# A change to a kernel

A Trainium2 kernel in Tile for eight cores. Each change is traced through the code before it is run; then its result is given, and at the end why.

## The inputs

From the reference program:

~~~python
kernel_name = 'mk_conv_seq_d1_conv_nchw384_a830e4'
def setup_float32(seed: int = 0):
    np.random.seed(seed)
    _w = jnp.asarray
    def _rec_inputs():
        import jax
        import jax.numpy as jnp
        _gk = jax.random.key(0)
        x = -0.0005058 + 1 * jax.random.normal(jax.random.fold_in(_gk, 1), (4, 384, 48, 48), jnp.float32)
        return x
    x = _rec_inputs()
    def _L0_conv_setup():
        import jax, jax.numpy as jnp
        import numpy as np
        from jax import lax
        DIM = 384
        NUM_HEADS = 8
        HEAD_DIM = DIM // NUM_HEADS
        KS = 7
        LN_EPS = 1e-06
        BN_EPS = 1e-05
        def _layernorm(t, g, b):
            mu = jnp.mean(t, axis=-1, keepdims=True)
            var = jnp.mean(jnp.square(t - mu), axis=-1, keepdims=True)
            return (t - mu) * lax.rsqrt(var + LN_EPS) * g + b
        key = jax.random.key(0)
        ks = jax.random.split(key, 8)
        B, C, H, W = (4, DIM, 48, 48)
        x = jax.random.normal(ks[0], (B, C, H, W), dtype=jnp.float32)
        conv_w = jax.random.normal(ks[1], (C, 1, KS, KS), dtype=jnp.float32) * (1.0 / KS)
        bn_gamma = jnp.ones((C,), jnp.float32)
        bn_beta = jnp.zeros((C,), jnp.float32)
        bn_mean = jnp.zeros((C,), jnp.float32)
        bn_var = jnp.ones((C,), jnp.float32)
        ln_gamma = jnp.ones((C,), jnp.float32)
        ln_beta = jnp.zeros((C,), jnp.float32)
        qkv_w = jax.random.normal(ks[2], (3 * C, C), dtype=jnp.float32) * C ** (-0.5)
        qkv_b = jnp.zeros((3 * C,), jnp.float32)
        proj_w = jax.random.normal(ks[3], (C, C), dtype=jnp.float32) * C ** (-0.5)
        proj_b = jnp.zeros((C,), jnp.float32)
        return dict(x=x, conv_w=conv_w, bn_gamma=bn_gamma, bn_beta=bn_beta, bn_mean=bn_mean, bn_var=bn_var, ln_gamma=ln_gamma, ln_beta=ln_beta, qkv_w=qkv_w, qkv_b=qkv_b, proj_w=proj_w, proj_b=proj_b)
    _L0_conv_all = _L0_conv_setup()
    _L0_conv_in = {k: v for k, v in _L0_conv_all.items() if k in ('conv_w', 'bn_gamma', 'bn_beta', 'bn_mean', 'bn_var', 'ln_gamma', 'ln_beta', 'qkv_w', 'qkv_b', 'proj_w', 'proj_b', )}
    del _L0_conv_all
    return {
        "x": x,
        "L0_conv_conv_w": _L0_conv_in["conv_w"],
        "L0_conv_bn_gamma": _L0_conv_in["bn_gamma"],
        "L0_conv_bn_beta": _L0_conv_in["bn_beta"],
        "L0_conv_bn_mean": _L0_conv_in["bn_mean"],
        "L0_conv_bn_var": _L0_conv_in["bn_var"],
        "L0_conv_ln_gamma": _L0_conv_in["ln_gamma"],
        "L0_conv_ln_beta": _L0_conv_in["ln_beta"],
        "L0_conv_qkv_w": _L0_conv_in["qkv_w"],
        "L0_conv_qkv_b": _L0_conv_in["qkv_b"],
        "L0_conv_proj_w": _L0_conv_in["proj_w"],
        "L0_conv_proj_b": _L0_conv_in["proj_b"],
    }
def setup_inputs():
    return {k: jnp.asarray(v).astype(jnp.bfloat16) for k, v in setup_float32(0).items()}
~~~

## The kernel

This version passes the check below.

~~~python
from contextlib import ExitStack
from concourse import mybir, masks, bass
from concourse.libnrt import PhysicalAddress, get_dma_mask_from_physical, logical_to_physical_core_id
F32 = mybir.dt.float32
BF = mybir.dt.bfloat16
AF = mybir.ActivationFunctionType
OP = mybir.AluOpType
ET = mybir.EngineType
PSUM = bass.MemoryType.PSUM
B, C, H, W = 4, 384, 48, 48
N = H * W
HALF = N // 2
CHUNKS = [(0, 256), (256, 256), (512, 256), (768, 256), (1024, 128)]
RCS = [(0, 6), (6, 5), (11, 5), (16, 6), (22, 2)]
NKB = N // 128
XR = 34
KW = 1152
SCALE = 48 ** -0.5
L_LO, L_HI = 1e-9, 1e16
L_CLIP = (1e-10, 1e18)
def input_shard_spec():
    return {"x": (("core_a", "core_b"), None, None, None)}
def phys_of(arm, logical):
    return PhysicalAddress.from_phys(logical_to_physical_core_id(logical, arm.pa.node_id, trn_type="TRN2"))
def mask_of(src, dst):
    return get_dma_mask_from_physical(src.phys, dst.phys)
def bcast(ap, axis, n):
    return ap.unsqueeze(axis).to_broadcast([*ap.shape[:axis], n, *ap.shape[axis:]])
class Fill:
    def __init__(self, gen):
        self.gen, self.ready, self.done, self.cost = gen, 0, False, None
    def peek(self, now):
        while not self.done and self.cost is None and self.ready <= now:
            self._next(now)
        return self.cost
    def _next(self, now):
        try:
            v = next(self.gen)
        except StopIteration:
            self.done = True
            return
        if isinstance(v, tuple):
            self.ready = now + v[1]
        else:
            self.cost = v
    def step(self, now):
        c, self.cost = self.cost, None
        self._next(now)
        return abs(c or 0)
    def finish(self):
        while not self.done:
            self.cost = None
            self._next(-100)
def kernel(tc, ins, outs):
    nc = tc.nc
    x = ins["x"]
    out = outs[0]
    pid = nc.partition_id()
    half = pid % 2
    es = ExitStack()
    cp = es.enter_context(tc.tile_pool(name="const", bufs=1))
    wp = es.enter_context(tc.tile_pool(name="work", bufs=2))
    w1p = es.enter_context(tc.tile_pool(name="work1", bufs=1))
    w3p = es.enter_context(tc.tile_pool(name="work3", bufs=3))
    pp = es.enter_context(tc.tile_pool(name="pt", bufs=6))
    def ct(shape, dt, name):
        return cp.tile(shape, dt, name=name)
    nc.scalar.preload_act_table_set("natural_log_exp_and_others")
    KV = ct([128, 2, 4, 2 * KW], BF, "KV")
    recv2 = nc.dram_tensor("recvb", [8, 3, 128, HALF], BF)
    mdr = nc.dram_tensor("mdr", [2, 72, 128], BF)
    flg = ct([128, 8, 2], BF, "flg")
    recv = [nc.dram_tensor("recv%d" % c, [8, 3, 128, n], BF) for c, (n0, n) in enumerate(CHUNKS)]
    man = es.enter_context(ExitStack())
    man.enter_context(tc.manual_schedule(engines={ET.PE, ET.Activation, ET.DVE, ET.Pool, ET.SP}))
    xs = x[0].rearrange("c h w -> c (h w)")
    xt = xs.rearrange("(t p) n -> p t n", p=128)
    x4src = xs.rearrange("(g p) n -> p g n", p=32)
    w4 = ct([128, 12, 35], BF, "w4")
    nc.gpsimd.memset(w4[96:128, :, 28:35], 0.0)
    xo = ct([128, 3, HALF], BF, "xo")
    X4 = ct([128, 12, XR, W], BF, "X4")
    qw = ct([96, 12, C], BF, "qw")
    qws = ins["L0_conv_qkv_w"].rearrange("(s p) c -> p s c", p=96)
    vecs = ct([128, 3, 8], BF, "vecs")
    qkb = ct([128, 8], BF, "qkb")
    vb = ct([128, 384], BF, "vb")
    pw = ct([128, 3, 8, 64], BF, "pw")
    nc.vector.memset(X4[:, :, 3:6, :].rearrange("p g r w -> p g (r w)"), 0.0)
    def x4_load(eng, j, r0, nr):
        dst_r = (1 - half) * 3 + (3 - j + r0)
        eng.dma_start(
            out=X4[32 * j:32 * j + 32, :, :, :].rearrange("p g r w -> p g (r w)")[:, :, bass.ds(dst_r * W, nr * W)],
            in_=x4src[:, :, bass.ds(half * (21 * W) + r0 * W, nr * W)])
    cwa = ins["L0_conv_conv_w"].rearrange("(g p) o a b -> p g (o a b)", p=32)
    for j in range(4):
        nk = 35 if j < 3 else 28
        nc.scalar.dma_start(out=w4[32 * j:32 * j + 32, :, 0:nk], in_=cwa[:, :, 7 * j:7 * j + nk])
    VECS = ["L0_conv_ln_gamma", "L0_conv_ln_beta", "L0_conv_bn_gamma", "L0_conv_bn_beta", "L0_conv_bn_mean", "L0_conv_bn_var",
            "L0_conv_proj_b"]
    for i, nme in enumerate(VECS[:6]):
        (nc.scalar if i < 3 else nc.gpsimd).dma_start(out=vecs[:, :, i:i + 1], in_=ins[nme].rearrange("(t p o) -> p t o", p=128, o=1))
    for j in range(4):
        x4_load(nc.sync, j, 0, 10 + j)
    nc.scalar.dma_start(out=qw[:, 4:8], in_=qws[:, 4:8])
    for k in range(3):
        nc.sync.dma_start(out=xo[:, :, 384 * k:384 * k + 384], in_=xt[:, :, bass.ds(half * HALF + 384 * k, 384)])
    nc.sync.dma_start(out=qw[:, 8:12], in_=qws[:, 8:12])
    for j in range(4):
        x4_load(nc.sync, j, 10 + j, 5)
    nc.sync.dma_start(out=qw[:, 0:4], in_=qws[:, 0:4])
    nc.vector.memset(qkb[:], 0.0)
    for e in range(2):
        nc.vector.memset(qkb[64 * e + 32:64 * e + 64, 4:8], 1.0)
    ident = ct([128, 128], BF, "ident")
    masks.make_identity(nc, ident[:])
    nc.gpsimd.memset(pw[:, :, :, 0:1].rearrange("p a b c -> p (a b) c"), 0.0)
    nc.gpsimd.memset(pw[:, :, :, 49:64].rearrange("p a b c -> p (a b) c"), 0.0)
    qb = ins["L0_conv_qkv_b"]
    for i, nme in enumerate(VECS[6:]):
        nc.gpsimd.dma_start(out=vecs[:, :, i + 6:i + 7], in_=ins[nme].rearrange("(t p o) -> p t o", p=128, o=1))
    for e in range(2):
        nc.gpsimd.dma_start(out=qkb[64 * e:64 * e + 48, :].unsqueeze(2),
                            in_=qb[0:768].rearrange("(s e p o) -> e p s o", e=2, p=48, o=1)[e])
    nc.gpsimd.dma_start(out=vb[:], in_=qb[768:1152].unsqueeze(0).to_broadcast([128, 384]))
    nc.gpsimd.memset(X4[:, :, 27:31, :].rearrange("p g r w -> p g (r w)"), 0.0)
    for j in range(4):
        x4_load(nc.sync, j, 15 + j, 12 - j)
    for k in range(3):
        nc.sync.dma_start(
            out=pw[:, k, :, 1:49],
            in_=ins["L0_conv_proj_w"][128 * k:128 * k + 128].rearrange("p (h d) -> p h d", d=48))
    cc = es.enter_context(tc.collective(replica_groups=[list(range(8))],
                                        shared_outs=[KV[:, 1], flg[:], recv2[:]] + [t[:] for t in recv],
                                        sems=6 + len(CHUNKS)))
    ones = ct([128, 512], BF, "ones")
    nc.vector.memset(ones[:], 1.0)
    m32 = ct([128, 32], BF, "m32")
    with nc.allow_low_precision(reason="sum of zeros and a one"):
        nc.vector.tensor_reduce(m32[:], ident[:].rearrange("p (j m) -> p m j", j=4), mybir.AxisListType.X, OP.add)
    D = ct([128, 12, 14, 32], BF, "D")
    for t in range(3):
        eng = nc.vector
        for a in range(2):
            eng.tensor_tensor(
                D[:, 4 * t:4 * t + 4, 7 * a:7 * a + 7, :],
                w4[:, 4 * t:4 * t + 4, 28 * a:28 * a + 7].unsqueeze(3).to_broadcast([128, 4, 7, 32]),
                m32[:].unsqueeze(1).unsqueeze(1).to_broadcast([128, 4, 7, 32]), OP.mult)
    wqk = ct([128, 3, 8, 128], BF, "wqk")
    nc.vector.memset(wqk[:].rearrange("p t s (e d) -> p (t s e) d", e=2)[:, :, 48:64], 0.0)
    wv = ct([128, 3, C], BF, "wv")
    Vown = KV[:, 0, :, KW:].rearrange("p a (k m) -> p a k m", m=64)
    nc.gpsimd.memset(Vown[:, :, :, 49:64], 0.0)
    nc.gpsimd.memset(Vown[:, :, :, 0:1], 1.0)
    e2 = ct([64, 128], BF, "e2")
    nc.vector.memset(e2[:], 0.0)
    nc.vector.memset(e2[0:1, 0:64], 1.0)
    nc.vector.memset(e2[32:33, 64:128], 1.0)
    lts = [ct([64, 256], F32, "lt%d" % i) for i in range(2)]
    rcs = [ct([64, 256], BF, "rc%d" % i) for i in range(2)]
    for i in range(2):
        nc.vector.memset(lts[i][:], 1.0)
        nc.vector.memset(rcs[i][:], 0.0)
    offs = ct([64, 256], F32, "offs")
    nc.gpsimd.memset(offs[:], 0.0)
    fl = ct([128, 2], BF, "fl")
    nc.gpsimd.memset(fl[:], 0.0)
    epsln = ct([128, 1], F32, "epsln")
    nc.vector.memset(epsln[:], 1e-6)
    epsbn = ct([128, 1], F32, "epsbn")
    nc.vector.memset(epsbn[:], 1e-5)
    SEL = [(0, 0), (0, 1), (1, 1), (1, 2), (2, 2), (2, 3)]
    sel = ct([128, 6, 128], BF, "sel")
    nc.gpsimd.memset(sel[:], 0.0)
    for i, (t, p) in enumerate(SEL):
        for e in range(2):
            c0 = max(96 * p + 48 * e, 128 * t)
            c1 = min(96 * p + 48 * e + 48, 128 * t + 128)
            if c1 > c0:
                m0 = 64 * e + c0 - (96 * p + 48 * e)
                nc.gpsimd.tensor_copy(sel[:, i, m0:m0 + c1 - c0], ident[:, c0 - 128 * t:c1 - 128 * t])
    vf = ct([128, 3, 8], F32, "vf")
    inv = ct([128, 3], F32, "inv")
    shf = ct([128, 3], F32, "shf")
    qkbf = ct([128, 8], F32, "qkbf")
    def vec_setup():
        nc.vector.tensor_copy(vf[:, :, 0:7], vecs[:, :, 0:7])
        nc.scalar.activation(inv[:], vf[:, :, 5], AF.Ln, bias=epsbn[:])
        nc.scalar.activation(inv[:], inv[:], AF.Exp, scale=-0.5)
        nc.vector.tensor_mul(inv[:], inv[:], vf[:, :, 2])
        nc.vector.tensor_mul(shf[:], inv[:], vf[:, :, 4])
        nc.vector.tensor_sub(shf[:], vf[:, :, 3], shf[:])
        nc.vector.tensor_copy(qkbf[:], qkb[:])
    xn = ct([128, 3, HALF], BF, "xn")
    QT = ct([128, 4, HALF], BF, "QT")
    lcv = ct([128, 3, HALF], BF, "lcv")
    lq = ct([128, 3, HALF], BF, "lq")
    wpT = ct([128, 4, C], BF, "wpT")
    on = ct([128, 4, HALF], BF, "on")
    ysb = [ct([128, 3, n], BF, "ysb%d" % c) for c, (n0, n) in enumerate(CHUNKS)]
    MM = 0.513
    class LN:
        def __init__(self, px, src, dst, n):
            self.px, self.src, self.dst, self.n = px, src, dst, n
        def mean(self, act):
            n = self.n
            ps = self.px([128, 512], F32)
            for t in range(3):
                nc.tensor.matmul(ps[:, 0:n], ones[:, 0:128], self.src[:, t, :], start=(t == 0), stop=(t == 2))
            self.ms = wp.tile([128, 384], BF, name="ms")
            if act:
                nc.scalar.activation(self.ms[:, 0:n], ps[:, 0:n], AF.Identity, scale=1.0 / C)
            else:
                nc.vector.tensor_scalar(self.ms[:, 0:n], ps[:, 0:n], 1.0 / C, None, OP.mult)
        def sub(self):
            n = self.n
            xc = w3p.tile([128, 3, 384], BF, name="xc")
            self.xc = xc[:, :, 0:n]
            nc.vector.tensor_tensor(self.xc, self.src, bcast(self.ms[:, 0:n], 1, 3), OP.subtract)
        def sq(self, eng):
            sq = wp.tile([128, 3, 384], BF, name="sq")
            self.s2 = sq[:, :, 0:self.n]
            if eng is nc.scalar:
                nc.scalar.activation(self.s2, self.xc, AF.Square)
            else:
                eng.tensor_tensor(self.s2, self.xc, self.xc, OP.mult)
        def var(self):
            n = self.n
            self.pv = self.px([128, 512], F32)
            for t in range(3):
                nc.tensor.matmul(self.pv[:, 0:n], ones[:, 0:128], self.s2[:, t, :], start=(t == 0), stop=(t == 2))
        def rstd(self):
            n = self.n
            lnv = w1p.tile([128, 384], F32, name="ln")
            nc.scalar.activation(lnv[:, 0:n], self.pv[:, 0:n], AF.Ln, scale=1.0 / C, bias=epsln[:])
            self.rs = wp.tile([128, 384], BF, name="rs")
            nc.scalar.activation(self.rs[:, 0:n], lnv[:, 0:n], AF.Exp, scale=-0.5)
        def mul(self):
            nc.vector.tensor_tensor(self.xc, self.xc, bcast(self.rs[:, 0:self.n], 1, 3), OP.mult)
        def aff(self, t, eng):
            if eng is nc.scalar:
                nc.scalar.activation(self.dst[:, t, :], self.xc[:, t, :], AF.Identity, scale=vf[:, t, 0:1], bias=vf[:, t, 1:2])
            else:
                eng.tensor_scalar(self.dst[:, t, :], self.xc[:, t, :], vf[:, t, 0:1], vf[:, t, 1:2], OP.mult, OP.add)
    def ln_gen(px, src, dst, n):
        yield -3 * n * MM
        ln = LN(px, src, dst, n)
        ln.mean(False)
        ln.sub()
        ln.sq(nc.vector)
        yield ("wait", 4)
        yield -3 * n * MM
        ln.px = pX
        ln.var()
        hold[0] = True
        yield ("wait", 1)
        ln.rstd()
        hold[0] = False
        yield ("wait", 0)
        ln.mul()
        for t in range(3):
            ln.aff(t, nc.vector)
    drain = [False]
    hold = [False]
    def pX(shape, dt):
        tl = psX.tile([128, 512], F32, name="px")
        return tl
    def k_gen(px, p, act):
        for k in range(3):
            yield -3 * 384 * MM
            ps = px([128, 512], F32)
            for t in range(3):
                nc.tensor.matmul(ps[:, 0:384], wqk[:, t, 4 + p, :], xn[:, t, 384 * k:384 * k + 384], start=(t == 0), stop=(t == 2))
            dst = KV[:, 0, p, 384 * k:384 * k + 384]
            if act or drain[0]:
                nc.scalar.activation(dst, ps[:, 0:384], AF.Identity, bias=qkbf[:, 4 + p:5 + p])
            else:
                nc.vector.tensor_scalar(dst, ps[:, 0:384], qkbf[:, 4 + p:5 + p], None, OP.add)
    def v_gen(px, p2):
        for kb0 in range(0, 9, 2):
            nb = min(2, 9 - kb0)
            yield -nb * 3 * 192 * MM
            ps = px([128, 512], F32)
            for b in range(nb):
                kb = kb0 + b
                for t in range(3):
                    nc.tensor.matmul(ps[:, 192 * b:192 * b + 192], xn[:, t, 128 * kb:128 * kb + 128],
                                     wv[:, t, 192 * p2:192 * p2 + 192], start=(t == 0), stop=(t == 2))
            for a in range(2):
                dst = KV[:, 0, 2 * p2 + a, KW + 128 * kb0:KW + 128 * (kb0 + nb)]
                v0 = 192 * p2 + 96 * a
                nc.vector.tensor_tensor(
                    dst.rearrange("p (b e m) -> p b e m", e=2, m=64)[:, :, :, 1:49],
                    ps[:, 0:192 * nb].rearrange("p (b a e d) -> p b a e d", a=2, e=2, d=48)[:, :, a],
                    bcast(vb[:, v0:v0 + 96].rearrange("p (e d) -> p e d", e=2), 1, nb), OP.add)
    ORDER = [(a, 3) for a in range(2)] + [(a, k) for a in range(2) for k in (0, 1, 2, 4, 5, 6)]
    conv_open = [False, False]
    def conv_gen(cx, r, t, before_evac=None):
        while conv_open[1]:
            yield ("wait", 1)
        conv_open[1] = True
        r0, nr = RCS[r]
        yield nr * W * 0.515
        conv_open[0] = True
        ps = cx([128, 512], F32)[:, 0:nr * W].rearrange("p (a b) -> p a b", a=nr)
        for s, (a, kx) in enumerate(ORDER):
            if s:
                yield nr * W * 0.515
            w0 = max(0, 3 - kx)
            w1 = min(W, W + 3 - kx)
            for i in range(4):
                g = 4 * t + i
                rr = 3 + r0 + 4 * a
                nc.tensor.matmul(ps[32 * i:32 * i + 32, :, w0:w1], D[:, g, 7 * a + kx, :],
                                 X4[:, g, rr:rr + nr, w0 + kx - 3:w1 + kx - 3],
                                 start=(s == 0), stop=(s == 13), tile_position=(0, 32 * i))
        if before_evac:
            before_evac()
        nc.vector.tensor_scalar(lcv[:, t, W * r0:W * (r0 + nr)], ps.rearrange("p a b -> p (a b)"),
                                inv[:, t:t + 1], shf[:, t:t + 1], OP.mult, OP.add)
        conv_open[0] = conv_open[1] = False
    def q_one(px, r, p, act):
        n0, n = W * RCS[r][0], W * RCS[r][1]
        ps = px([128, 512], F32)
        mm = [(wqk[:, t, p, :], xn[:, t, n0:n0 + n]) for t in range(3)]
        mm += [(sel[:, i, :], lq[:, t, n0:n0 + n]) for i, (t, pp_) in enumerate(SEL) if pp_ == p]
        for i, (l, rr) in enumerate(mm):
            nc.tensor.matmul(ps[:, 0:n], l, rr, start=(i == 0), stop=(i == len(mm) - 1))
        if act or drain[0]:
            nc.scalar.activation(QT[:, p, n0:n0 + n], ps[:, 0:n], AF.Identity, bias=qkbf[:, p:p + 1])
        else:
            nc.vector.tensor_scalar(QT[:, p, n0:n0 + n], ps[:, 0:n], qkbf[:, p:p + 1], None, OP.add)
    def rc_gen(cx, px, r):
        n0, n = W * RCS[r][0], W * RCS[r][1]
        for t in range(1 if r == 1 else 0, 3):
            yield from conv_gen(cx, r, t)
            yield ("wait", 1)
        yield from ln_gen(px, lcv[:, :, n0:n0 + n], lq[:, :, n0:n0 + n], n)
        yield ("wait", 3)
        for p in range(4):
            yield -(4 if p in (0, 3) else 5) * n * MM
            q_one(px, r, p, False)
    def emit_kv_send(p):
        for arm in tc.SwitchCoreId([ET.Pool], n=128):
            dst = phys_of(arm, arm.logical ^ 1)
            cc.remote_dma(KV[:, 1, p], KV[:, 0, p], remote_sem=cc.sems[p], pid=dst.pnc, routing_id=dst.rid,
                          dma_engine_mask=mask_of(arm.pa, dst))
        cc.wait_inc(cc.sems[p], 16, acquire=[KV[:, 1, p]])
    def run(*gens):
        for g in gens:
            for v in g:
                pass
    def part(g):
        for v in g:
            if isinstance(v, tuple):
                return
    with tc.tile_pool(name="psP", bufs=8, space=PSUM) as psP:
        def px0(shape, dt):
            tl = psP.tile([128, 512], F32, name="pp")
            return tl
        def w_tr(s, act):
            pt = px0(None, None)
            pv = pt[:].bitcast(BF)[:, 0:288].rearrange("p (t m) -> p t m", t=3)
            for t in range(3):
                nc.tensor.transpose(pv[:, t, :], qw[:, s, 128 * t:128 * t + 128], ident[0:96, 0:96])
            if s < 8:
                dst = wqk[:, :, s, :].rearrange("p t (e d) -> p t e d", e=2)[:, :, :, 0:48]
                srcv = pv.rearrange("p t (e d) -> p t e d", e=2)
            else:
                dst = wv[:, :, 96 * (s - 8):96 * (s - 8) + 96]
                srcv = pv
            if act:
                nc.scalar.copy(dst, srcv)
            else:
                nc.vector.tensor_copy(dst, srcv)
        warm = px0(None, None)
        for i in range(9):
            nc.tensor.matmul(warm[:], ones[:, 0:128], ones[:], start=True, stop=True)
        n_l = W * RCS[0][1]
        L = [LN(px0, xo[:, :, 384 * k:384 * k + 384], xn[:, :, 384 * k:384 * k + 384], 384) for k in range(3)]
        LL = LN(px0, lcv[:, :, 0:n_l], lq[:, :, 0:n_l], n_l)
        V, S, P = nc.vector, nc.scalar, nc.gpsimd
        for s in (4, 5, 6, 7):
            w_tr(s, True)
        for i in range(5):
            nc.tensor.matmul(warm[:], ones[:, 0:128], ones[:], start=True, stop=True)
        run(conv_gen(px0, 0, 0, vec_setup))
        L[0].mean(True)
        L[0].sub()
        L[0].sq(V)
        run(conv_gen(px0, 0, 1))
        L[1].mean(True)
        L[2].mean(True)
        L[1].sub()
        L[1].sq(S)
        L[2].sub()
        L[2].sq(P)
        run(conv_gen(px0, 0, 2))
        L[0].var()
        L[0].rstd()
        w_tr(8, True)
        LL.mean(True)
        L[0].mul()
        L[0].aff(0, V)
        L[0].aff(1, S)
        L[0].aff(2, P)
        LL.sub()
        LL.sq(V)
        L[1].var()
        L[1].rstd()
        w_tr(9, True)
        w_tr(0, True)
        L[2].var()
        L[2].rstd()
        L[1].mul()
        L[1].aff(0, V)
        c1 = conv_gen(px0, 1, 0)
        for i in range(7):
            next(c1)
        LL.var()
        LL.rstd()
        L[1].aff(1, S)
        L[1].aff(2, P)
        kg = k_gen(px0, 0, True)
        next(kg)
        next(kg)
        run(c1)
        LL.mul()
        LL.aff(0, V)
        LL.aff(1, S)
        LL.aff(2, V)
        L[2].mul()
        L[2].aff(0, V)
        L[2].aff(1, S)
        L[2].aff(2, P)
        next(kg)
        vg = v_gen(px0, 0)
        for i in range(4):
            next(vg)
        q_one(px0, 0, 0, True)
        run(kg)
        run(vg)
        emit_kv_send(0)
        for s in (1, 2, 3):
            w_tr(s, True)
        for s in (10, 11):
            w_tr(s, False)
    man.close()
    psS = es.enter_context(tc.tile_pool(name="psS", bufs=2, space=PSUM))
    psO = es.enter_context(tc.tile_pool(name="psO", bufs=1, space=PSUM))
    psX = es.enter_context(tc.tile_pool(name="psX", bufs=1, space=PSUM))
    psC = es.enter_context(tc.tile_pool(name="psC", bufs=1, space=PSUM))
    od = out.rearrange("b (t p) h w -> b p t (h w)", p=128)
    ob4 = out.rearrange("b c h w -> b c (h w)")
    flip = [0]
    def px(shape, dt):
        flip[0] ^= 1
        return pX(shape, dt) if conv_open[0] or flip[0] else cx(shape, dt)
    def cx(shape, dt):
        tl = psC.tile([128, 512], F32, name="cx")
        return tl
    def q0_gen(p):
        yield -(4 if p in (0, 3) else 5) * W * RCS[0][1] * MM
        q_one(px, 0, p, False)
    def wp_gen():
        for k in range(3):
            yield -4 * 128 * MM
            pt = px([128, 512], F32)
            pv = pt[:].bitcast(BF)[:, 0:512].rearrange("p (a m) -> p a m", a=4)
            for p in range(4):
                nc.tensor.transpose(pv[:, p, :], pw[:, k, 2 * p:2 * p + 2, :].rearrange("p a b -> p (a b)"), ident[:])
            nc.vector.tensor_copy(wpT[:, :, 128 * k:128 * k + 128], pv)
    def emit_gather(c):
        n0, n = CHUNKS[c]
        for arm in tc.SwitchCoreId([ET.Pool, ET.SP], n=128):
            r = arm.logical % 8
            if r:
                dst = phys_of(arm, arm.logical - r)
                cc.remote_dma(recv[c][r].rearrange("t p n -> p t n"), ysb[c][:], remote_sem=cc.sems[4 + c], pid=dst.pnc, routing_id=dst.rid,
                              dma_engine_mask=mask_of(arm.pa, dst))
            else:
                total = 0
                for q in range(1, 8):
                    total += bin(mask_of(phys_of(arm, arm.logical + q), arm.pa)).count("1")
                nc.sync.dma_start(out=od[0][:, :, n0:n0 + n], in_=ysb[c][:])
                cc.wait_inc(cc.sems[4 + c], total, acquire=[recv[c][:]])
                rv = recv[c][:].rearrange("(b f) t p n -> f b (t p) n", f=2)
                for f in (1, 0):
                    b0 = 1 - f
                    nc.sync.dma_start(out=ob4[b0:4][:, :, f * HALF + n0:f * HALF + n0 + n], in_=rv[f][b0:4])
    PASSES = [(c, p) for c in range(len(CHUNKS)) for p in range(4)]
    groups = []
    for (c, p) in PASSES:
        per = 512 // CHUNKS[c][1]
        gl = [list(range(i, min(i + per, NKB))) for i in range(0, NKB, per)]
        for gi, kl in enumerate(gl):
            groups.append((c, p, kl, gi == 0, gi == len(gl) - 1))
    def emit_S(g, rows=48):
        c, p, kl, first, last = groups[g]
        n0, n = CHUNKS[c]
        ps = psS.tile([128, 2, 512], F32, name="ps")
        for k, kb in enumerate(kl):
            for ch in range(2):
                for e in range(2):
                    k0 = (kb % 9) * 128 + 64 * ch
                    nc.tensor.matmul(ps[64 * ch:64 * ch + 64, e, k * n:k * n + n],
                                     KV[64 * e:64 * e + rows, kb // 9, p, k0:k0 + 64],
                                     QT[64 * e:64 * e + rows, p, n0:n0 + n], start=True, stop=True)
        return ps
    def emit_exp(g, ps):
        c, p, kl, first, last = groups[g]
        n = CHUNKS[c][1] * len(kl)
        pt = pp.tile([128, 2, 512], BF, name="pt")
        nc.scalar.activation(pt[:, :, 0:n], ps[:, :, 0:n], AF.Exp, scale=SCALE)
        return pt
    def emit_PV(g, pt, po):
        c, p, kl, first, last = groups[g]
        n = CHUNKS[c][1]
        for k, kb in enumerate(kl):
            for rh in range(2):
                for e in range(2):
                    v0 = KW + (kb % 9) * 128 + 64 * e
                    nc.tensor.matmul(po[64 * e:64 * e + 64, rh, 0:n],
                                     KV[64 * rh:64 * rh + 64, kb // 9, p, v0:v0 + 64],
                                     pt[64 * rh:64 * rh + 64, e, k * n:k * n + n],
                                     start=(first and k == 0), stop=(last and k == len(kl) - 1))
    norms = {c: [] for c in range(len(CHUNKS))}
    def norm_gen(c, p, po, guard=True):
        n0, n = CHUNKS[c]
        lt, rc = lts[p % 2], rcs[p % 2]
        oa = wp.tile([128, 256], F32, name="oa")
        nc.vector.tensor_copy(oa[:, 0:n], po[:, 0, 0:n])
        ob = wp.tile([128, 256], F32, name="ob")
        nc.vector.tensor_tensor(ob[:, 0:n], oa[:, 0:n], po[:, 1, 0:n], OP.add)
        for e in range(2):
            nc.vector.tensor_scalar(lt[32 * e:32 * e + 1, 0:n], ob[64 * e:64 * e + 1, 0:n], *L_CLIP, OP.max, OP.min)
        if guard:
            off = offs[0:33, 0:n]
            clip = wp.tile([33, 256], F32, name="clip")[:, 0:n]
            nc.gpsimd.tensor_scalar(clip, lt[0:33, 0:n], L_LO, L_HI, OP.max, OP.min)
            nc.gpsimd.tensor_tensor(clip, clip, lt[0:33, 0:n], OP.subtract)
            nc.gpsimd.tensor_tensor(clip, clip, clip, OP.mult)
            nc.gpsimd.tensor_tensor(off, off, clip, OP.add)
        with nc.allow_low_precision(reason="1/l rounded to bf16"):
            for q in range(0, n, 64):
                nc.vector.reciprocal(rc[0:33, q:q + 64], lt[0:33, q:q + 64])
        yield ("wait", 6 if n == 256 else 3)
        while hold[0]:
            yield ("wait", 1)
        pb = px([128, 512], F32)
        for e in range(2):
            nc.tensor.matmul(pb[64 * e:64 * e + 64, 0:n], e2[:, 64 * e:64 * e + 64], rc[:, 0:n], start=True, stop=True)
        nc.vector.tensor_tensor(on[:, p, n0:n0 + n], ob[:, 0:n], pb[:, 0:n], OP.mult)
    def emit_flags():
        fm = ct([64, 1], F32, "fm")
        nc.vector.tensor_reduce(fm[:], offs[:], mybir.AxisListType.X, OP.max)
        nc.vector.tensor_scalar(fm[:], fm[:], 0.0, None, OP.is_equal)
        nc.vector.tensor_scalar(fl[0:64, 0:1], fm[:], -1.0, 1.0, OP.mult, OP.add)
        cc.remote_dma_broadcast_einops(flg[:], fl[:], remote_sem=cc.sems[4 + len(CHUNKS)], repeat="R p f -> S p R f")
        cc.wait_inc(cc.sems[4 + len(CHUNKS)], 16, acquire=[flg[:]])
    def proj_gen(c):
        n0, n = CHUNKS[c]
        while not all(f.done for f in norms[c]):
            yield ("wait", 1)
        for k in range(3):
            yield -4 * n * MM
            ps = px([128, 512], F32)
            for p in range(4):
                nc.tensor.matmul(ps[:, 0:n], wpT[:, p, 128 * k:128 * k + 128], on[:, p, n0:n0 + n], start=(p == 0), stop=(p == 3))
            nc.vector.scalar_tensor_tensor(ysb[c][:, k, :], ps[:, 0:n], vf[:, k, 6:7], xo[:, k, n0:n0 + n], OP.add, OP.add)
            if k == 2:
                if c == len(CHUNKS) - 1:
                    emit_flags()
                emit_gather(c)
    def kv_gen(p):
        yield from k_gen(px, p, False)
        while not v23.done and p > 1:
            yield ("wait", 1)
        emit_kv_send(p)
    v23 = Fill(v_gen(px, 1))
    fills = [
        ((0, 1), Fill(kv_gen(1))),
        ((0, 1), Fill(q0_gen(1))),
        ((0, 2), v23),
        ((0, 2), Fill(kv_gen(2))),
        ((0, 2), Fill(q0_gen(2))),
        ((0, 3), Fill(kv_gen(3))),
        ((0, 3), Fill(q0_gen(3))),
        ((1, 0), Fill(wp_gen())),
        ((1, 0), Fill(rc_gen(cx, px, 1))),
        ((2, 0), Fill(rc_gen(cx, px, 2))),
        ((3, 0), Fill(rc_gen(cx, px, 3))),
        ((4, 0), Fill(rc_gen(cx, px, 4))),
    ]
    post = []
    TARGET = 950.0
    with tc.manual_schedule(engines={ET.PE, ET.Activation}):
        G = len(groups)
        pts = {}
        po = None
        pv_next = 0
        def do_pv(upto):
            nonlocal pv_next, po
            while pv_next <= upto:
                c, p, kl, first, last = groups[pv_next]
                if first:
                    po = psO.tile([128, 2, 512], F32, name="po")
                emit_PV(pv_next, pts.pop(pv_next), po)
                if last:
                    f = Fill(norm_gen(c, p, po))
                    f.peek(clk)
                    post.append(f)
                    norms[c].append(f)
                    if p == 3:
                        fills.insert(0, (None, Fill(proj_gen(c))))
                pv_next += 1
        def burst(budget, only=None):
            used, banks, moved = 0.0, 0, True
            for k, f in fills:
                f.peek(clk)
            while moved:
                moved = False
                for k, f in list(fills):
                    c = f.peek(clk)
                    if f.done:
                        fills.remove((k, f))
                        continue
                    if c is None or used + abs(c) > budget:
                        continue
                    if c < 0:
                        if hold[0] or banks >= (1 if conv_open[0] else 2):
                            continue
                        banks += 1
                    used += f.step(clk)
                    moved = True
            return used
        def need(g):
            if g >= G or not groups[g][3]:
                return
            nonlocal clk
            key = groups[g][:2]
            drain[0] = True
            while True:
                mine = [(k, f) for k, f in fills if k is not None and k <= key]
                if not mine:
                    break
                moved = False
                for k, f in mine:
                    c = f.peek(clk)
                    if c is not None and not (c < 0 and hold[0]):
                        f.step(clk)
                        moved = True
                        if c < 0 and conv_open[0]:
                            for k2, f2 in fills:
                                for i in range(4):
                                    if (f2.peek(clk) or 0) > 0:
                                        f2.step(clk)
                    if f.done:
                        fills.remove((k, f))
                        moved = True
                if not moved:
                    burst(450)
                    clk += 1
            drain[0] = False
        now = clk = 0
        need(0)
        pss = {0: emit_S(0)}
        j = 0
        for now in range(G):
            clk += 1
            if groups[now][3]:
                j = 0
            pts[now] = emit_exp(now, pss.pop(now))
            if now + 1 < G and groups[now + 1][3] and any(k is not None and k <= groups[now + 1][:2] for k, f in fills):
                do_pv(now - 1)
            need(now + 1)
            if now + 1 < G:
                pss[now + 1] = emit_S(now + 1)
            for f in list(post):
                f.peek(clk)
                if f.done:
                    post.remove(f)
            if j % 3 != 1 or not burst(TARGET):
                if pv_next <= now - 1:
                    do_pv(now - 1)
            j += 1
        now = G
        do_pv(G - 1)
        for f in post:
            f.finish()
        for k, f in fills:
            f.finish()
    red = ct([128, 1], BF, "red")
    with nc.allow_low_precision(reason="small whole numbers"):
        nc.vector.tensor_reduce(red[:], flg[:].rearrange("p r f -> p (r f)"), mybir.AxisListType.X, OP.add)
    pf = pX(None, None)
    nc.tensor.matmul(pf[0:1, 0:1], red[:], ones[:, 0:1], start=True, stop=True)
    bad = ct([1, 1], mybir.dt.int32, "bad")
    nc.vector.tensor_copy(bad[:], pf[0:1, 0:1])
    badr = nc.values_load(bad[:], min_val=0, max_val=1024)
    with tc.If(badr > 0):
        mq = wp.tile([128, 72], F32, name="mq", bufs=1)
        for p in range(4):
            for e in range(2):
                for qb in range(9):
                    m3 = wp.tile([128, 3], F32, name="m3")
                    for k in range(3):
                        ps = psS.tile([128, 2, 512], F32, name="ps")
                        for i in range(2):
                            kk = 2 * k + i
                            nc.tensor.matmul(ps[:, i, 0:384], QT[64 * e:64 * e + 48, p, 128 * qb:128 * qb + 128],
                                             KV[64 * e:64 * e + 48, kk // 3, p, 384 * (kk % 3):384 * (kk % 3) + 384],
                                             start=True, stop=True)
                        nc.vector.tensor_reduce(m3[:, k:k + 1], ps[:, :, 0:384], mybir.AxisListType.XY, OP.max)
                    u = (2 * p + e) * 9 + qb
                    nc.vector.tensor_reduce(mq[:, u:u + 1], m3[:], mybir.AxisListType.X, OP.max)
        mh = wp.tile([128, 2, 72], BF, name="mh", bufs=1)
        mhT = wp.tile([72, 2, 128], BF, name="mhT", bufs=1)
        nc.vector.tensor_scalar(mh[:, 0], mq[:], -1.0, None, OP.mult)
        nc.vector.scalar_tensor_tensor(mh[:, 1], mq[:], -1.0, mh[:, 0], OP.mult, OP.subtract)
        for i in range(2):
            pt = pX(None, None)[0:72, 0:64].bitcast(BF)
            nc.tensor.transpose(pt, mh[:, i], ident[:])
            nc.vector.tensor_copy(mhT[:, i], pt)
            nc.sync.dma_start(out=mdr[i], in_=mhT[:, i])
            for u in range(8):
                r = 64 * (u % 2) + 48 + i
                nc.sync.dma_start(out=QT[r:r + 1, u // 2, :],
                                  in_=mdr[i, 9 * u:9 * u + 9].rearrange("a b -> (a b)").unsqueeze(0))
        for g, (c, p, kl, first, last) in enumerate(groups):
            if first:
                po = psO.tile([128, 2, 512], F32, name="po")
            emit_PV(g, emit_exp(g, emit_S(g, 50)), po)
            if last:
                for v in norm_gen(c, p, po, False):
                    pass
                n0, n = CHUNKS[c]
                for k in range(3 if p == 3 else 0):
                    ps = pX(None, None)
                    for q in range(4):
                        nc.tensor.matmul(ps[:, 0:n], wpT[:, q, 128 * k:128 * k + 128], on[:, q, n0:n0 + n], start=(q == 0), stop=(q == 3))
                    nc.vector.scalar_tensor_tensor(xn[:, k, n0:n0 + n], ps[:, 0:n], vf[:, k, 6:7], xo[:, k, n0:n0 + n], OP.add, OP.add)
        for arm in tc.SwitchCoreId([ET.Pool, ET.SP], n=128):
            r = arm.logical % 8
            sem = cc.sems[5 + len(CHUNKS)]
            if r:
                dst = phys_of(arm, arm.logical - r)
                cc.remote_dma(recv2[r].rearrange("t p n -> p t n"), xn[:], remote_sem=sem, pid=dst.pnc, routing_id=dst.rid,
                              dma_engine_mask=mask_of(arm.pa, dst))
            else:
                total = 0
                for q in range(1, 8):
                    total += bin(mask_of(phys_of(arm, arm.logical + q), arm.pa)).count("1")
                nc.sync.dma_start(out=od[0][:, :, 0:HALF], in_=xn[:])
                cc.wait_inc(sem, total, acquire=[recv2[:]])
                rv = recv2[:].rearrange("(b f) t p n -> f b (t p) n", f=2)
                for f in (1, 0):
                    nc.sync.dma_start(out=ob4[1 - f:4][:, :, f * HALF:f * HALF + HALF], in_=rv[f][1 - f:4])
    es.close()
~~~

## The check

Each version is built for the chip and then run in the instruction-level simulator with its race detector on. The run must end, and the outputs must be finite and agree with the reference within bounds. A version can fail by a data race, a semaphore race, a deadlock, NaN or inf, wrong values, a read of memory that it has not written, or a refusal by the build. The simulator fills memory that was never written with NaN and refuses most reads of bytes that still belong to an earlier tile. Tile gives a tile its slot at its first write; tiles of one tag take their slots in the order in which the code first writes them, while other ready work may be reordered; a deadlock over slots is found when the kernel is built.

## Change 1, to the kernel above

~~~diff
--- before.py
+++ after.py
@@ -152,16 +152,11 @@
     Vown = KV[:, 0, :, KW:].rearrange("p a (k m) -> p a k m", m=64)
     nc.gpsimd.memset(Vown[:, :, :, 49:64], 0.0)
     nc.gpsimd.memset(Vown[:, :, :, 0:1], 1.0)
-    e2 = ct([64, 128], BF, "e2")
+    e2 = ct([128, 2], BF, "e2")
     nc.vector.memset(e2[:], 0.0)
-    nc.vector.memset(e2[0:1, 0:64], 1.0)
-    nc.vector.memset(e2[32:33, 64:128], 1.0)
-    lts = [ct([64, 256], F32, "lt%d" % i) for i in range(2)]
-    rcs = [ct([64, 256], BF, "rc%d" % i) for i in range(2)]
-    for i in range(2):
-        nc.vector.memset(lts[i][:], 1.0)
-        nc.vector.memset(rcs[i][:], 0.0)
-    offs = ct([64, 256], F32, "offs")
+    nc.vector.memset(e2[0:1, 0:1], 1.0)
+    nc.vector.memset(e2[64:65, 1:2], 1.0)
+    offs = ct([128, 4], F32, "offs")
     nc.gpsimd.memset(offs[:], 0.0)
     fl = ct([128, 2], BF, "fl")
     nc.gpsimd.memset(fl[:], 0.0)
@@ -527,35 +522,41 @@
     norms = {c: [] for c in range(len(CHUNKS))}
     def norm_gen(c, p, po, guard=True):
         n0, n = CHUNKS[c]
-        lt, rc = lts[p % 2], rcs[p % 2]
+        nh = n // 64
         oa = wp.tile([128, 256], F32, name="oa")
         nc.vector.tensor_copy(oa[:, 0:n], po[:, 0, 0:n])
-        ob = wp.tile([128, 256], F32, name="ob")
+        ob = w3p.tile([128, 256], BF, name="ob")
         nc.vector.tensor_tensor(ob[:, 0:n], oa[:, 0:n], po[:, 1, 0:n], OP.add)
-        for e in range(2):
-            nc.vector.tensor_scalar(lt[32 * e:32 * e + 1, 0:n], ob[64 * e:64 * e + 1, 0:n], *L_CLIP, OP.max, OP.min)
+        yield ("wait", 2)
+        while hold[0]:
+            yield ("wait", 1)
+        lp = px([128, 512], F32)
+        for h in range(n // 128):
+            nc.tensor.matmul(lp[:, 2 * h:2 * h + 2], ob[:, 128 * h:128 * h + 128], e2[:], start=True, stop=True)
+        lt = w3p.tile([128, 4], F32, name="lt")[:, 0:nh]
+        nc.vector.tensor_scalar(lt, lp[:, 0:nh], *L_CLIP, OP.max, OP.min)
+        rc = w3p.tile([128, 4], BF, name="rc")
+        with nc.allow_low_precision(reason="1/l rounded to bf16"):
+            nc.vector.reciprocal(rc[:, 0:nh], lt)
         if guard:
-            off = offs[0:33, 0:n]
-            clip = wp.tile([33, 256], F32, name="clip")[:, 0:n]
-            nc.gpsimd.tensor_scalar(clip, lt[0:33, 0:n], L_LO, L_HI, OP.max, OP.min)
-            nc.gpsimd.tensor_tensor(clip, clip, lt[0:33, 0:n], OP.subtract)
+            off = offs[:, 0:nh]
+            clip = wp.tile([128, 4], F32, name="clip")[:, 0:nh]
+            nc.gpsimd.tensor_scalar(clip, lt, L_LO, L_HI, OP.max, OP.min)
+            nc.gpsimd.tensor_tensor(clip, clip, lt, OP.subtract)
             nc.gpsimd.tensor_tensor(clip, clip, clip, OP.mult)
             nc.gpsimd.tensor_tensor(off, off, clip, OP.add)
-        with nc.allow_low_precision(reason="1/l rounded to bf16"):
-            for q in range(0, n, 64):
-                nc.vector.reciprocal(rc[0:33, q:q + 64], lt[0:33, q:q + 64])
-        yield ("wait", 6 if n == 256 else 3)
+        yield ("wait", 2)
         while hold[0]:
             yield ("wait", 1)
         pb = px([128, 512], F32)
-        for e in range(2):
-            nc.tensor.matmul(pb[64 * e:64 * e + 64, 0:n], e2[:, 64 * e:64 * e + 64], rc[:, 0:n], start=True, stop=True)
+        for h in range(n // 128):
+            nc.tensor.matmul(pb[:, 128 * h:128 * h + 128], bcast(rc[:, 2 * h:2 * h + 2], 2, 64), ident[:], start=True, stop=True)
         nc.vector.tensor_tensor(on[:, p, n0:n0 + n], ob[:, 0:n], pb[:, 0:n], OP.mult)
     def emit_flags():
-        fm = ct([64, 1], F32, "fm")
+        fm = ct([128, 1], F32, "fm")
         nc.vector.tensor_reduce(fm[:], offs[:], mybir.AxisListType.X, OP.max)
         nc.vector.tensor_scalar(fm[:], fm[:], 0.0, None, OP.is_equal)
-        nc.vector.tensor_scalar(fl[0:64, 0:1], fm[:], -1.0, 1.0, OP.mult, OP.add)
+        nc.vector.tensor_scalar(fl[:, 0:1], fm[:], -1.0, 1.0, OP.mult, OP.add)
         cc.remote_dma_broadcast_einops(flg[:], fl[:], remote_sem=cc.sems[4 + len(CHUNKS)], repeat="R p f -> S p R f")
         cc.wait_inc(cc.sems[4 + len(CHUNKS)], 16, acquire=[flg[:]])
     def proj_gen(c):
@@ -676,7 +677,7 @@
             need(now + 1)
             if now + 1 < G:
                 pss[now + 1] = emit_S(now + 1)
-            for f in list(post):
+            for f in list(post) if j % 3 == 1 else ():
                 f.peek(clk)
                 if f.done:
                     post.remove(f)
~~~

### Trace

1. The diff, hunk by hunk.
- Hunk 1: `e2` goes from [64,128] to [128,2] with ones at (0,0) and (64,1). `lts` and `rcs` (fixed buffers) are removed. `offs` goes from [64,256] to [128,4].
- Hunk 2: in `norm_gen`, `ob` becomes BF in `w3p` (three slots). A PSUM tile `lp` from `px` and the `w3p` tiles `lt` and `rc` are new, and `clip` shrinks. The matmuls into `pb` use a broadcast `rc` as stationary and `ident` as moving. There are two waits of 2 where there was one of 6 or 3.
- Hunk 2 also: in `emit_flags`, `fm` is [128,1] and `fl[:, 0:1]` is written on all rows.
- Hunk 3: `post` is peeked only when `j % 3 == 1`.

2. Are any removed names still read? `lts` and `rcs` were read only in `norm_gen`, which now makes its own `lt` and `rc`. `e2` is read only in the new `lp` matmul, and `offs` in `norm_gen` and `emit_flags`. No stale reader remains.

3. Is the first matmul right? `ob[:, 128*h:128*h+128]` is stationary with K=128 and M=128, and `e2[:]` is moving with two columns. By the Trainium skill's TensorE page a matmul is lhsT.T @ rhs, so `lp[m, 2h+e]` = sum over k of `ob[k,128h+m]*e2[k,e]` = `ob[64e,128h+m]`. Row 64e is the denominator, because `Vown[:, :, :, 0:1]` is set to 1.0 and `emit_PV` puts head e at `po[64*e:64*e+64]`. The other 126 rows meet zeros, so they must be finite. Columns 49:64 of V are memset to 0, and columns 1:49 are written by `v_gen` or arrive from the peer. All of `e2` is memset before the two ones, which start at partitions 0 and 64. The product is sound, and both operands are BF.

4. Does the second `start=True` in `lp` lose the first result? For n=256, h=0 writes columns 0:2 and h=1 writes 2:4 of one bank. The PSUM page says `first_mm` clears bits and not data, and neither group accumulates further. The values at 0:2 stay. The same holds for `pb`, columns 0:128 and 128:256.

5. Are all columns read also written? For n=256, `nh` = 4: `lp[:, 0:4]` is written by two matmuls, `lt` is four wide, and `rc[:, 0:4]` is full. For n=128, `nh` = 2: one matmul, `lp[:, 0:2]`, `rc[:, 0:2]`, and the `pb` loop takes h=0 only. No unwritten column of `rc` is read. `offs` columns 2:4 always have their memset.

6. Is the `pb` matmul right? `bcast(rc[:, 2*h:2*h+2], 2, 64)` has shape [128, 2, 64] with step 0 in the last dim, so stationary column m = 64e+d holds `rc[:, 2h+e]`. With `ident` moving, `pb[64e+d, 128h+q]` = `rc[q, 2h+e]` = 1/l for head e, query 128h+q. That is the factor `on` needs, and `ob` sits in the same rows.

7. Is that operand legal? Dim 0 steps one row over 128 partitions, and later dims are element steps with counts 2 and 64, total 128 columns. The SBUF page describes an operand as a start and step/num pairs, 4-D, and the TensorE page's fast weight load takes column steps from -1,023 to 1,024, which includes 0. The Trainium skill does not say that a two-dim stationary with a zero step is refused, nor that it is accepted. No printed matmul has one: the transpose of `pw` merges its dims first. This is a residual build risk that stays open.

8. The DVE operands. `ob` adds `oa` in SBUF and `po` in PSUM, one PSUM input. `lt` reads `lp` alone. `on` takes `ob` from SBUF and `pb` from PSUM. The reciprocal to BF stays inside `allow_low_precision`. Pool touches only `lt`, `clip` and `offs`, all SBUF.

9. Does the rounding of `ob` to bf16 matter? It adds at most about 2^-8 relative to numerator and denominator. The reciprocal and `on` were bf16 before. The attention term is then projected and added to `xo`, so the extra error is of the size already present.

10. PSUM slots: can `lp` stall PE for ever? `psX` and `psC` have one slot each. `lp` is written by PE and read only by DVE `lt`, and DVE is not in this `manual_schedule`. A later `px` tile waits only on that DVE read. The dangerous case is `ln_gen`, where `var` fills `pX` and ACT reads it a later step in `rstd`. There `hold[0] = True` covers the gap, and the new code tests `while hold[0]` before `lp` and again before `pb`. With a conv open, `px` returns `pX` since `conv_open[0]` is set, so the conv's `psC` bank is not requested.

11. How many norms overlap, with `ob`, `lt` and `rc` on three slots and the peek thinned? A pass has 9 groups (n=256) or 5 (n=128). The last group's PV runs in the next pass at j=0, clk T; the first peek emits `oa` and `ob`, ready at T+2. j=1 is T+1, too early. j=4 is T+4: `lp` through `clip`, ready T+6. In a 9-group pass j=7 is T+7: `pb` and `on`, done. In a 5-group pass the next norm is born at T+5, and the older finishes at j=1, T+6. So two are alive at most in the last chunk.

12. What does `hold` add? It can be set in a burst at some j with j%3 == 1. The post peek three steps later still sees it, then that step's burst runs `rstd` and clears it. One peek is lost: `lp` at j=7 and `pb` at j=1 of the next pass, still two alive. `need` may add clk or clear hold, which only makes norms ready sooner. A fourth `ob` waiting on a first whose `pb` lies later in PE order does not occur.

13. Does anything wait on a norm that is peeked too rarely? `proj_gen` yields while `norms[c]` is unfinished. The fourth norm of chunk 0 ends at j=7 of (1,0), or at j=1 of (1,1), and the burst follows the post loop. At the end `for f in post: f.finish()` precedes `f.finish()` of the fills, so the last projection finds all done. `need` waits only for keyed fills, which do not wait on norms. Is the `for` line parsed as wanted? It iterates the conditional expression, an empty tuple otherwise.

14. Flags: clip equals `lt` for l in [1e-9, 1e16], so differences are exactly 0, `fm` is 1 and `fl[:, 0:1]` is 0. The worst count is 128 rows times 8 cores = 1024, equal to `max_val=1024`. All `offs` updates precede `emit_flags`, since every norm is done. Semaphore counts are untouched.

15. The recovery branch calls `norm_gen(c, p, po, False)` to exhaustion; `rc` and `lp` are made outside the guard, and `hold` is False by then. SBUF use falls: about 4 KiB of constants go and the work tiles shrink.

16. Weighing: no fault was found in values, slots or ordering. The riskiest new access is the zero-step `bcast(rc...)` stationary, whose values are closed by step 6 and whose legality rests on the step-and-count encoding in step 7. The slot risk is closed by the two `while hold[0]` tests and the count in step 11. The forecast is that the version passes, with a build refusal the main alternative and a slot deadlock next.

Verdict before the run: it passes the check (chance of passing: 80 in 100).

### Result

The version was refused by the build.

~~~text
AssertionError: matmul: the stationary operand (lhsT) lowers to [[4, 128], [1, 2], [0, 64]], which must be a [K, M] pattern with exactly one free dimension (got 3 dims including the partition dim); slice or rearrange lhsT so its free dims merge (the compiler back end: "RHS AP can only have one free dimension")
~~~

## Trying a fix

Step 7 left this open as a build risk. The refused operand is `bcast(rc[:, 2 * h:2 * h + 2], 2, 64)`: `[4, 128]` is the row of `rc`, `[1, 2]` the two heads, `[0, 64]` the repeat. A step of 1 and a step of 0 cannot merge; a dense copy can.

~~~diff
--- before.py
+++ after.py
@@ -539,4 +539,6 @@
         with nc.allow_low_precision(reason="1/l rounded to bf16"):
             nc.vector.reciprocal(rc[:, 0:nh], lt)
+        rb = w3p.tile([128, 256], BF, name="rb")
+        nc.vector.tensor_copy(rb[:, 0:n].rearrange("p (h d) -> p h d", d=64), bcast(rc[:, 0:nh], 2, 64))
         if guard:
             off = offs[:, 0:nh]
@@ -551,5 +553,5 @@
         pb = px([128, 512], F32)
         for h in range(n // 128):
-            nc.tensor.matmul(pb[:, 128 * h:128 * h + 128], bcast(rc[:, 2 * h:2 * h + 2], 2, 64), ident[:], start=True, stop=True)
+            nc.tensor.matmul(pb[:, 128 * h:128 * h + 128], rb[:, 128 * h:128 * h + 128], ident[:], start=True, stop=True)
         nc.vector.tensor_tensor(on[:, p, n0:n0 + n], ob[:, 0:n], pb[:, 0:n], OP.mult)
     def emit_flags():
~~~

The stationary becomes 128 adjacent columns of `rb`, one free dim, and column 64e+d of slice h still holds `rc[:, 2h+e]`. The copy fills `n` = 64 * `nh` columns, so no unwritten byte is read. `rb` costs 1.5 KiB per partition, under what the removed buffers free, and its three slots follow the count of steps 11 and 12. The main risk left is a second fault hidden behind the refusal, such as a slot deadlock. Chance of passing: 83 in 100.

The patched version passed the check.

The run bears out the merge rule: with the dense `rb` as stationary operand the build and the simulator pass, though the patched version was not run on a chip. The patch cures the fault for the check. It adds one DVE copy per norm and 1.5 KiB per partition for `rb`. Writing the reciprocal straight into 64 adjacent copies per column would be another place to mend, not tried.

## Why change 1 failed

The rule that decides comes from the build's message: a matmul's stationary operand, DoubleRow modes with their 3D pattern apart, must lower to [K, M] with exactly one free dimension. Two free dimensions of count above 1 merge only if the outer step equals the inner step times the inner count, and 0 × 64 is 0, not 1. Before the change the matmuls into `pb` took `e2[:, 64 * e:64 * e + 64]` as stationary operand, a plain column slice with one free dimension, and no broadcast.

On a chip. The build refuses this version, so no program exists and nothing reaches a chip.

The trace in hindsight. Step 7 failed. Step 6 had formed the right shape, "[128, 2, 64] with step 0 in the last dim", but step 7 left legality "a residual build risk that stays open" while step 16 forecast a pass. Step 7 leaned on the SBUF page's general 4-D encoding, which is wider than the matmul's limit on its stationary operand, and doubted "a two-dim stationary with a zero step" without separating the two. Step 16 then rested the legality on "the step-and-count encoding in step 7", which does not decide it: the build refuses the operand all the same.

Step 7 did see the useful hint that no printed matmul has such an operand: the `pw` operand is explicitly merged by `.rearrange("p a b -> p (a b)")`, and the stationary `wqk[:, t, p, :]`, `xn[:, t, 128 * kb:128 * kb + 128]` and KV slices each have one free dimension. Working out whether steps 1 and 0 merge would have isolated the novelty.

Steps 3 and 6 hold on recount, and the patched version's pass agrees with them. Step 11's slot count was not tested on the failing version, because the build stopped first. The patched version, with `rb` on three slots as well, built without a deadlock, but that does not prove the hand-traced count itself. Step 16 named the right access as the riskiest but gave it too little weight.

To carry over. When a change broadcasts a multi-column slice into a matmul's stationary operand, write out its [step, count] list and check that the free dimensions merge into one. A zero-step dimension of count above 1 behind a dimension of count above 1 and nonzero step does not merge.
